# A change to a kernel

A Trainium2 kernel in Tile. Each change is traced through the code before it is run; then its result is given, and at the end why.

## The inputs

From the reference program:

~~~python
kernel_name = 'mk_adaln_d1_jaxref_r8_f4a0f6'
~~~

The reference program's inputs, by name, type and shape:

~~~text
L0_attn_x: float32 [2, 1024, 256]
L0_attn_Wq: float32 [256, 2048]
L0_attn_bq: float32 [2048]
L0_attn_Wk: float32 [256, 2048]
L0_attn_bk: float32 [2048]
L0_attn_Wv: float32 [256, 2048]
L0_attn_bv: float32 [2048]
L0_attn_Wo: float32 [2048, 256]
L0_attn_bo: float32 [256]
L0_ffn_wq_gate: int32 [704, 256]
L0_ffn_s_gate: float32 [704]
L0_ffn_wq_up: int32 [704, 256]
L0_ffn_s_up: float32 [704]
L0_ffn_wq_down: int32 [256, 704]
L0_ffn_s_down: float32 [256]
L0_c: float32 [2, 256]
L0_wmod: float32 [256, 1536]
~~~

## The kernel

This version passes the check below.

~~~python
from contextlib import ExitStack
import numpy as np
import concourse.bass as bass
import concourse.tile as tile
from concourse import mybir
from concourse.bass import ts
from concourse.masks import make_identity
from concourse._compat import with_exitstack
F32 = mybir.dt.float32
I32 = mybir.dt.int32
AF = mybir.ActivationFunctionType
ALU = mybir.AluOpType
PSUM = bass.MemoryType.PSUM
P = 128
B, S, D = 2, 1024, 256
H, DH = 16, 128
HID = 704
NT = S // P
KC = D // P
HG = 2
NG = H // HG
NF = (HID + P - 1) // P
QB = 512
NB = S // QB
EPS = 1e-5
ZERO_POINT = 128.0
SCALE = DH ** -0.5
MASKED = -1e37
FLT_MAX = float(np.finfo(np.float32).max)
@with_exitstack
def adaln_block(ctx: ExitStack, tc: tile.TileContext, a, cos_d, sin_d, out):
    nc = tc.nc
    pool = lambda name, bufs, **k: ctx.enter_context(tc.tile_pool(name=name, bufs=bufs, **k))
    const = pool("const", 1)
    small = pool("small", 6)
    xnp = pool("xn", 4)
    fpool = pool("f", 2)
    ps_a = pool("ps_a", 2, space=PSUM)
    ps_o = pool("ps_o", 1, space=PSUM)
    ps_y = pool("ps_y", 1, space=PSUM)
    ps_sc = pool("ps_sc", 2, space=PSUM)
    x = [const.tile([P, NT, D], F32, name=f"x{b}") for b in range(B)]
    x_d = a["L0_attn_x"]
    rows = xnp.tile([P, D], F32, tag="xn", name="rows")[:48, :P]
    rows_s = const.tile([2 + 2 * NF, P], F32, name="rows_s")
    row_c = xnp.tile([P, D], F32, tag="xn", name="row_c")[: B * KC, :P]
    R_BQ, R_BK, R_BV = 0, 16, 32
    R_SD, R_SG, R_SU = 0, 2, 2 + NF
    full = (HID // P) * P
    wmod = fpool.tile([P, KC, 6 * D], F32, tag="f", name="wmod")
    def load_wmod(eng, c0, c1):
        for k in range(KC):
            eng.dma_start(wmod[:, k, c0:c1], a["L0_wmod"][k * P : (k + 1) * P, c0:c1])
    nc.scalar.dma_start(row_c, a["L0_c"].rearrange("b (k p) -> (b k) p", p=P))
    load_wmod(nc.scalar, 0, 2 * D)
    for t in range(NT):
        nc.sync.dma_start(x[0][:, t, :], x_d[0, ts(t, P), :])
    ident = const.tile([P, P], F32, name="ident")
    make_identity(nc, ident)
    ones = const.tile([P, P], F32, name="ones")
    nc.gpsimd.memset(ones, 1.0)
    warm = const.tile([P, 1], F32, name="warm")
    nc.scalar.activation(warm, ones[:, :1], AF.Silu)
    for r, name in ((R_BQ, "L0_attn_bq"), (R_BK, "L0_attn_bk"), (R_BV, "L0_attn_bv")):
        nc.scalar.dma_start(rows[r : r + H, :], a[name].rearrange("(h p) -> h p", p=P))
    eps_t = const.tile([P, 1], F32, name="eps_t")
    nc.gpsimd.memset(eps_t, EPS)
    mask = const.tile([P, NT, P], F32, name="mask")
    nc.gpsimd.memset(mask, 0.0)
    nc.gpsimd.affine_select(
        out=mask[:, NT - 1, :],
        in_=mask[:, NT - 1, :],
        compare_op=ALU.is_ge,
        fill=MASKED,
        base=0,
        pattern=[[-1, P]],
        channel_multiplier=1,
    )
    nc.gpsimd.memset(rows_s, 0.0)
    cols = const.tile([P, 48], F32, name="cols")
    cols_s = const.tile([P, 2 + 2 * NF], F32, name="cols_s")
    modT = const.tile([P, 4, KC, B], F32, name="modT")
    gate = {
        (n, b): const.tile([P, D], F32, name=f"g{n}{b}") for n in ("a", "b") for b in range(B)
    }
    bo_bc = const.tile([P, D], F32, name="bo_bc")
    bvacc = const.tile([P, D], F32, name="bvacc")
    sc = const.tile([P, B, KC], F32, name="sc")
    def modulation(which):
        pm = ps_a.tile([P, 512], F32, tag="a", name=f"pm{which}")
        for n in range(2):
            m = 3 * (which // 2) + n
            for f in range(KC):
                at = (n * KC + f) * B
                for k in range(KC):
                    nc.tensor.matmul(
                        pm[:, at : at + B],
                        wmod[:, k, m * D + f * P : m * D + (f + 1) * P],
                        sc[:, :, k],
                        start=(k == 0),
                        stop=(k == KC - 1),
                    )
        pms[which] = pm
    pms = {}
    def shift_scale(which):
        nc.vector.tensor_copy(
            modT[:, which : which + 2].rearrange("p n f b -> p (n f b)"),
            pms[which][:, : 2 * KC * B],
        )
        nc.vector.tensor_scalar(modT[:, which + 1], modT[:, which + 1], 1.0, None, ALU.add)
    sc_bcs = []
    def gates(n, b):
        if not sc_bcs:
            t = fpool.tile([P, B, KC, P], F32, tag="f", name="sc_bc")
            for b_ in range(B):
                for k in range(KC):
                    nc.gpsimd.tensor_scalar(t[:, b_, k, :], ones, sc[:, b_, k : k + 1], None, ALU.mult)
            sc_bcs.append(t)
        m = {"a": 2, "b": 5}[n]
        pg = ps_a.tile([P, 512], F32, tag="a", name=f"pg_{n}{b}")
        for k in range(KC):
            nc.tensor.matmul(
                pg[:, :D],
                sc_bcs[0][:, b, k, :],
                wmod[:, k, m * D : (m + 1) * D],
                start=(k == 0),
                stop=(k == KC - 1),
            )
        sgn = xnp.tile([P, D], F32, tag="xn", name=f"sgn_{n}{b}")
        nc.vector.tensor_scalar(sgn, pg[:, :D], 0.0, 2.0, ALU.is_ge, ALU.mult)
        mag = xnp.tile([P, D], F32, tag="xn", name=f"mag_{n}{b}")
        nc.vector.tensor_scalar(mag, pg[:, :D], -1.0, None, ALU.mult)
        nc.vector.scalar_tensor_tensor(mag, pg[:, :D], 0.25, mag, ALU.max, ALU.max)
        nc.vector.scalar_tensor_tensor(gate[n, b], sgn, -1.0, mag, ALU.add, ALU.mult)
    def turn_rows(src, name):
        n = src.shape[0]
        pt = ps_a.tile([P, 512], F32, tag="a", name=f"pt_{name}")
        nc.tensor.transpose(pt[:, :n], src, ident[:n, :n])
        return pt[:, :n]
    hpool = pool("hT", 1)
    wpool = pool("w", 2)
    vpool = pool("v", 2)
    qkpool = pool("qk", 2)
    rot = pool("rot", 2)
    ppool = pool("p", 3)
    ptpool = pool("pT", 1)
    opool = pool("attnT", 2)
    cos_t = hpool.tile([P, S], F32, tag="cs0", name="cos_t")
    sin_t = hpool.tile([P, S], F32, tag="cs1", name="sin_t")
    stats = {}
    def ln_stats(b, name, t):
        if t == 0:
            stats[b, name] = (
                small.tile([P, NT, 2], F32, tag="mv", name=f"mv_{name}{b}", bufs=2),
                small.tile([P, NT], F32, tag="rstd", name=f"rstd_{name}{b}", bufs=2),
            )
        st = small.tile([P, 6], F32, tag="st", name=f"st_{name}{b}_{t}")
        nc.vector.bn_stats(st, x[b][:, t, :])
        nc.vector.bn_aggr(stats[b, name][0][:, t, :], st)
    def ln_sqrt(b, name, t0, t1):
        mv, rstd = stats[b, name]
        nc.scalar.activation(rstd[:, t0:t1], mv[:, t0:t1, 1], AF.Sqrt, bias=eps_t)
    xns = {}
    def ln_scale(b, name, blk):
        mv, rstd = stats[b, name]
        sl = ts(blk, 4)
        nc.vector.reciprocal(rstd[:, sl], rstd[:, sl])
        for t in range(4 * blk, 4 * blk + 4):
            xn = xnp.tile([P, D], F32, tag="xn", name=f"xn_{name}{b}_{t}")
            nc.vector.tensor_scalar(
                xn, x[b][:, t, :], mv[:, t, 0:1], rstd[:, t : t + 1], ALU.subtract, ALU.mult
            )
            xns[b, name, t] = xn
    def ln_turn(b, name, blk, which, dest):
        for f in range(KC):
            pt = ps_a.tile([P, 512], F32, tag="a", name=f"ptx_{name}{b}_{blk}_{f}")
            for j in range(4):
                nc.tensor.transpose(
                    pt[:, ts(j, P)], xns[b, name, 4 * blk + j][:, ts(f, P)], ident
                )
            nc.vector.tensor_scalar(
                dest[:, f, :],
                pt,
                modT[:, which + 1, f, b : b + 1],
                modT[:, which, f, b : b + 1],
                ALU.mult,
                ALU.add,
            )
    wT = {n: const.tile([P, KC, HID], F32, name=f"w{n}T") for n in ("gate", "up")}
    wdT = [const.tile([P, NF, D], F32, name=f"wdT{b}") for b in range(B)]
    deqs = {}
    def ffn_weight_load(n, r_s):
        raw = fpool.tile([P, NF, D], I32, tag="f", name=f"raw_{n}")
        src = a[f"L0_ffn_wq_{n}"]
        nc.scalar.dma_start(raw[:, : NF - 1, :], src[:full].rearrange("(c p) d -> p c d", p=P))
        nc.scalar.dma_start(raw[: HID - full, NF - 1, :], src[full:])
        deq = fpool.tile([P, NF, D], F32, tag="f", name=f"deq_{n}")
        for c in range(NF):
            m = min(P, HID - c * P)
            nc.gpsimd.tensor_scalar(
                deq[:m, c, :],
                raw[:m, c, :],
                -ZERO_POINT,
                cols_s[:m, r_s + c : r_s + c + 1],
                ALU.add,
                ALU.mult,
            )
        deqs[n] = deq
    def ffn_weight_turn(n, k):
        for c0, c1 in ((0, 4), (4, NF)):
            pt = ps_a.tile([P, 512], F32, tag="a", name=f"ptw_{n}{k}{c0}")
            for c in range(c0, c1):
                m = min(P, HID - c * P)
                nc.tensor.transpose(
                    pt[:, (c - c0) * P : (c - c0) * P + m], deqs[n][:m, c, ts(k, P)], ident[:m, :m]
                )
            w = min(c1 * P, HID) - c0 * P
            nc.scalar.copy(wT[n][:, k, c0 * P : c0 * P + w], pt[:, :w])
    def ffn_down_load():
        raw = fpool.tile([P, KC, HID], I32, tag="f", name="raw_down")
        nc.scalar.dma_start(raw, a["L0_ffn_wq_down"].rearrange("(k p) h -> p k h", p=P))
        deq = fpool.tile([P, KC, NF * P], F32, tag="f", name="deq_down")
        nc.gpsimd.memset(deq[:, :, HID:], 0.0)
        for k in range(KC):
            nc.gpsimd.tensor_scalar(
                deq[:, k, :HID],
                raw[:, k, :],
                -ZERO_POINT,
                cols_s[:, R_SD + k : R_SD + k + 1],
                ALU.add,
                ALU.mult,
            )
        deqs["down"] = deq
    def ffn_down_turn(c0):
        pt = ps_a.tile([P, 512], F32, tag="a", name=f"ptw_down{c0}")
        for c in range(c0, c0 + 2):
            for k in range(KC):
                nc.tensor.transpose(
                    pt[:, (c - c0) * D + k * P : (c - c0) * D + (k + 1) * P],
                    deqs["down"][:, k, ts(c, P)],
                    ident,
                )
        for b in range(B):
            nc.vector.tensor_tensor(
                wdT[b][:, c0 : c0 + 2, :],
                pt.rearrange("p (c d) -> p c d", c=2),
                gate["b", b].unsqueeze(1).to_broadcast([P, 2, D]),
                ALU.mult,
            )
    hT = {}
    def load_proj(b, g):
        w = {}
        for n in ("q", "k", "v"):
            t = wpool.tile([P, KC, HG * DH], F32, tag=f"w{n}", name=f"w{n}_{b}{g}")
            nc.sync.dma_start(
                t, a[f"L0_attn_W{n}"][:, ts(g, HG * DH)].rearrange("(k p) n -> p k n", p=P)
            )
            w[n] = t
        weights[b, g] = w
    def load_out(b, g):
        t = wpool.tile([P, HG, D], F32, tag="wo", name=f"wo_{b}{g}")
        nc.sync.dma_start(
            t, a["L0_attn_Wo"][ts(g, HG * DH), :].rearrange("(h p) d -> p h d", p=P)
        )
        if b == 0:
            for h in range(HG):
                c = R_BV + g * HG + h
                bw = small.tile([P, D], F32, tag="bw", name=f"bw_{g}{h}", bufs=2)
                nc.gpsimd.tensor_scalar(bw, t[:, h, :], cols[:, c : c + 1], None, ALU.mult)
                nc.gpsimd.tensor_tensor(bvacc, bvacc, bw, ALU.add)
        for h in range(HG):
            nc.gpsimd.tensor_tensor(t[:, h, :], t[:, h, :], gate["a", b], ALU.mult)
        weights[b, g]["o"] = t
    gbo = {}
    def bias_row():
        pb = ps_y.tile([P, 512], F32, tag="y", name="pbias")
        nc.tensor.matmul(pb[:, :D], ones, bvacc, start=True, stop=True)
        nc.vector.tensor_tensor(bo_bc, pb[:, :D], bo_bc, ALU.add)
        for b in range(B):
            gbo[b] = const.tile([P, D], F32, name=f"gbo{b}")
            nc.gpsimd.tensor_tensor(gbo[b], gate["a", b], bo_bc, ALU.mult)
    def add_bias(b, t):
        nc.gpsimd.tensor_tensor(x[b][:, t, :], x[b][:, t, :], gbo[b], ALU.add)
    vs, qks, outs, dens, rdens, probs, pTs = {}, {}, {}, {}, {}, {}, {}
    weights = {}
    def project_v(b, g, t):
        if t == 0:
            vs[b, g] = vpool.tile([P, NT, HG * DH], F32, tag="v", name=f"v_{b}{g}")
        pv = ps_a.tile([P, 512], F32, tag="a", name=f"pv_{b}{g}{t}")
        for j in range(2):
            n, r = divmod(t + j, QB // P)
            for k in range(KC):
                nc.tensor.matmul(
                    pv[:, ts(j, HG * DH)],
                    hT[b, n][:, k, ts(r, P)],
                    weights[b, g]["v"][:, k, :],
                    start=(k == 0),
                    stop=(k == KC - 1),
                )
        nc.scalar.copy(vs[b, g][:, t : t + 2, :].rearrange("p t d -> p (t d)"), pv)
    def project_qk(u, s, n):
        b, g, h = u
        head = g * HG + h
        if n == 0:
            qks[u, s] = qkpool.tile([P, S], F32, tag=f"{s}T", name=f"{s}T_{b}{g}{h}")
        dst = qks[u, s]
        pq = ps_a.tile([P, 512], F32, tag="a", name=f"p{s}_{b}{g}{h}{n}")
        for k in range(KC):
            nc.tensor.matmul(
                pq,
                weights[b, g][s][:, k, ts(h, DH)],
                hT[b, n][:, k, :],
                start=(k == 0),
                stop=(k == KC - 1),
            )
        c = (R_BQ if s == "q" else R_BK) + head
        sl, half = ts(n, QB), DH // 2
        r1 = rot.tile([P, QB], F32, tag="r1", name=f"r1_{s}{b}{g}{h}{n}")
        for to, of in ((slice(0, half), slice(half, DH)), (slice(half, DH), slice(0, half))):
            nc.scalar.activation(r1[to], pq[of], AF.Identity, bias=cols[of, c : c + 1])
        nc.vector.scalar_tensor_tensor(
            dst[:, sl], pq, cols[:, c : c + 1], cos_t[:, sl], ALU.add, ALU.mult
        )
        nc.gpsimd.tensor_tensor(r1, r1, sin_t[:, sl], ALU.mult)
        nc.gpsimd.tensor_tensor(dst[:, sl], dst[:, sl], r1, ALU.add)
    def score(u, i):
        b, g, h = u
        tag = f"{b}{g}{h}{i}"
        qT, kT = qks[u, "q"], qks[u, "k"]
        L = (i + 1) * P
        if i == 0:
            dens[u] = small.tile([P, NT], F32, tag="den", name=f"den_{tag}", bufs=3)
            rdens[u] = small.tile([P, NT], F32, tag="rden", name=f"rden_{tag}", bufs=3)
        ps = ps_sc.tile([P, S], F32, tag="sc", name=f"ps_{tag}")
        for c in range(0, L, 512):
            e = min(L, c + 512)
            nc.tensor.matmul(ps[:, c:e], qT[:, ts(i, P)], kT[:, c:e], start=True, stop=True)
        nmax = small.tile([P, 1], F32, tag="nmax", name=f"nmax_{tag}")
        nc.vector.tensor_tensor_reduce(
            ps[:, :L],
            ps[:, :L],
            mask[:, NT - 1 - i :, :].rearrange("p t k -> p (t k)"),
            -SCALE,
            FLT_MAX,
            ALU.add,
            ALU.min,
            nmax,
        )
        return ps, nmax
    def expo(u, i, ps, nmax):
        b, g, h = u
        tag = f"{b}{g}{h}{i}"
        L = (i + 1) * P
        p = ppool.tile([P, S], F32, tag="p", name=f"p_{tag}")
        nc.scalar.activation(
            p[:, :L], ps[:, :L], AF.Exp, bias=nmax, scale=-1.0, accum_out=dens[u][:, i : i + 1]
        )
        probs[u, i] = p
    t32 = [const.tile([P, 4, 4, 4 * (j + 1), 32], F32, name=f"t32_{j}") for j in range(NB)]
    def turned(u, i):
        b, g, h = u
        blk, j = divmod(i, 4)
        p = probs.pop((u, i))
        nc.vector.transpose(
            t32[blk][:, :, j, : i + 1, :].rearrange("p c k b -> p k c b"),
            p[:, : (i + 1) * P].rearrange("p (k c a) -> p k c a", c=4, a=32),
        )
        if j < 3:
            return
        pT = ptpool.tile(
            [P, 4, 4, 4 * (blk + 1), 32], F32, tag=f"pT{blk}", name=f"pT_{b}{g}{h}{blk}"
        )
        pTs[u, blk] = pT
        for c in range(4):
            for r in range(4):
                nc.sync.dma_start(pT[ts(c, 32), r], t32[blk][ts(r, 32), c])
    pos = {}
    def values(u, blk, k0, k1):
        b, g, h = u
        if blk == 0 and k0 == 0:
            outs[u] = opool.tile([P, S], F32, tag="o", name=f"o_{b}{g}{h}")
        if k0 == 0:
            pos[u, blk] = ps_o.tile([P, 512], F32, tag="o", name=f"po_{b}{g}{h}{blk}")
        po = pos[u, blk]
        last = 4 * blk + 3
        pT = pTs[u, blk].rearrange("p r i k b -> p i r k b")
        for k in range(k0, k1):
            off = max(0, k - 4 * blk)
            nc.tensor.matmul(
                po[:, off * P :],
                vs[b, g][:, k, ts(h, DH)],
                pT[:, off:, :, k, :],
                start=(k == 0),
                stop=(k == last),
            )
        if k1 == last + 1:
            nc.scalar.copy(outs[u][:, ts(blk, QB)], po)
    def project_out(u, t):
        b, g, h = u
        if t % 4 == 0:
            nc.vector.reciprocal(rdens[u][:, t : t + 4], dens[u][:, t : t + 4])
        py = ps_y.tile([P, 512], F32, tag="y", name=f"py_{b}{g}{h}{t}")
        nc.tensor.matmul(
            py[:, :D], outs[u][:, ts(t, P)], weights[b, g]["o"][:, h, :], start=True, stop=True
        )
        nc.vector.scalar_tensor_tensor(
            x[b][:, t, :], py[:, :D], rdens[u][:, t : t + 1], x[b][:, t, :], ALU.mult, ALU.add
        )
    h2s, gTs = {}, {}
    def new_h2(b, blk):
        tag = (f"hT{blk}", f"cs{blk}")[b]
        h2s[b, blk] = hpool.tile([P, KC, QB], F32, tag=tag, name=f"h2_{b}{blk}")
        return h2s[b, blk]
    def hidden(b, blk, c):
        if c == 0:
            gTs[b, blk] = fpool.tile([P, NF, QB], F32, tag="f", name=f"gT_{b}{blk}")
        m = min(P, HID - c * P)
        pg = ps_sc.tile([P, S], F32, tag="sc", name=f"pgu_{b}{blk}{c}")
        for j, n in enumerate(("gate", "up")):
            for k in range(KC):
                nc.tensor.matmul(
                    pg[:m, ts(j, QB)],
                    wT[n][:, k, c * P : c * P + m],
                    h2s[b, blk][:, k, :],
                    start=(k == 0),
                    stop=(k == KC - 1),
                )
        sg = ppool.tile([P, QB], F32, tag="p", name=f"sg_{b}{blk}{c}")
        nc.scalar.activation(sg[:m], pg[:m, :QB], AF.Silu)
        nc.vector.tensor_tensor(gTs[b, blk][:m, c, :], sg[:m], pg[:m, QB:], ALU.mult)
    def down(b, blk, j):
        t = blk * 4 + j
        pd = ps_y.tile([P, 512], F32, tag="y", name=f"pd_{b}{t}")
        for c in range(NF):
            m = min(P, HID - c * P)
            nc.tensor.matmul(
                pd[:, :D],
                gTs[b, blk][:m, c, ts(j, P)],
                wdT[b][:m, c, :],
                start=(c == 0),
                stop=(c == NF - 1),
            )
        yo = rot.tile([P, D], F32, tag="r1", name=f"yo_{b}{t}")
        nc.vector.tensor_tensor(yo, pd[:, :D], x[b][:, t, :], ALU.add)
        nc.sync.dma_start(out[b, ts(t, P), :], yo)
    units = [(b, g, h) for b in range(B) for g in range(NG) for h in range(HG)]
    N = len(units)
    def extras(n, i):
        if n == 0 and i in (4, 6):
            gates("a", i // 2 - 2)
            if i == 4:
                load_out(0, 0)
        if n == 1 and i in (1, 4):
            gates("b", i // 4)
        if n == 1 and i == 7:
            modulation(2)
            shift_scale(2)
        if n == 2 and i == 1:
            nc.vector.tensor_copy(cols_s, turn_rows(rows_s, "rows_s"))
        if n == 2 and i == 4:
            nc.gpsimd.dma_start(
                x[1], x_d[1].rearrange("(t p) d -> p t d", p=P)
            )
        if n == 3 and i == 2:
            ffn_weight_load("gate", R_SG)
        if n == 4 and i in (1, 5):
            ffn_weight_turn("gate", i // 4)
        if n == 5 and i == 2:
            ffn_weight_load("up", R_SU)
        if n == 6 and i in (1, 5):
            ffn_weight_turn("up", i // 4)
        if n == 7 and i == 2:
            ffn_down_load()
        if n == 8 and i in (1, 3, 5):
            ffn_down_turn(i - 1)
        if n == 13:
            ln_stats(1, "a", i)
        if n == 14 and i == 1:
            ln_sqrt(1, "a", 0, NT)
        if n == 14 and i in (3, 6):
            ln_scale(1, "a", i // 3 - 1)
        if n == 14 and i in (5, 7):
            blk = i // 2 - 2
            hT[1, blk] = hpool.tile([P, KC, QB], F32, tag=f"hT{blk}", name=f"hT1_{blk}")
            ln_turn(1, "a", blk, 0, hT[1, blk])
        if n == 14 and i == 2:
            bias_row()
        if n == 15:
            add_bias(0, i)
        if n == 20:
            add_bias(1, i)
        if n == 28:
            ln_stats(0, "b", i)
        if n == 29 and i == 1:
            ln_sqrt(0, "b", 0, NT)
        if n == 30 and i in (4, 6):
            ln_scale(0, "b", i // 2 - 2)
        if n == 30 and i in (5, 7):
            blk = i // 2 - 2
            ln_turn(0, "b", blk, 2, new_h2(0, blk))
    with tc.manual_schedule():
        load_proj(0, 0)
        for t_d, t in ((cos_d, cos_t), (sin_d, sin_t)):
            nc.scalar.dma_start(t[:, :QB], t_d[:, :QB])
        pc = turn_rows(row_c, "row_c")
        nc.scalar.activation(sc.rearrange("p b k -> p (b k)"), pc, AF.Silu)
        for t in range(4):
            ln_stats(0, "a", t)
        ln_sqrt(0, "a", 0, 4)
        modulation(0)
        pr = turn_rows(rows, "rows")
        for t in range(4, 6):
            ln_stats(0, "a", t)
        ln_scale(0, "a", 0)
        for blk in range(NB):
            hT[0, blk] = hpool.tile([P, KC, QB], F32, tag=f"hT{blk}", name=f"hT0_{blk}")
        shift_scale(0)
        nc.vector.tensor_copy(cols, pr)
        ln_turn(0, "a", 0, 0, hT[0, 0])
        for s in ("q", "k"):
            project_qk(units[0], s, 0)
        for t in range(6, NT):
            ln_stats(0, "a", t)
        ln_sqrt(0, "a", 4, NT)
        ln_scale(0, "a", 1)
        ln_turn(0, "a", 1, 0, hT[0, 1])
        for t_d, t in ((cos_d, cos_t), (sin_d, sin_t)):
            nc.sync.dma_start(t[:, QB:], t_d[:, QB:])
        load_wmod(nc.sync, 2 * D, 6 * D)
        for s in ("q", "k"):
            project_qk(units[0], s, 1)
        for t in (0, 2):
            project_v(0, 0, t)
        nc.gpsimd.memset(bvacc, 0.0)
        for t in t32:
            nc.gpsimd.memset(t, 0.0)
        nc.gpsimd.dma_start(rows_s[R_SD : R_SD + 2, :], a["L0_ffn_s_down"].rearrange("(k p) -> k p", p=P))
        for r, name in ((R_SG, "L0_ffn_s_gate"), (R_SU, "L0_ffn_s_up")):
            nc.gpsimd.dma_start(rows_s[r : r + NF - 1, :], a[name][:full].rearrange("(k p) -> k p", p=P))
            nc.gpsimd.dma_start(
                rows_s[r + NF - 1 : r + NF, : HID - full],
                a[name][full:].rearrange("(k p) -> k p", k=1),
            )
        nc.gpsimd.dma_start(
            bo_bc, a["L0_attn_bo"].rearrange("(o d) -> o d", o=1).to_broadcast([P, D])
        )
        for n, u in enumerate(units):
            b, g, h = u
            prev = units[n - 1] if n else None
            nxt = units[n + 1] if n + 1 < N else None
            nb, ng = (b, g + 1) if g + 1 < NG else (b + 1, 0)
            more = nb < B
            for i in range(NT):
                ps, nmax = score(u, i)
                if i >= 1:
                    turned(u, i - 1)
                elif prev:
                    turned(prev, NT - 1)
                expo(u, i, ps, nmax)
                if i < 4 and n > 1:
                    project_out(units[n - 2], 4 + i)
                if i >= 4 and prev:
                    project_out(prev, i - 4)
                if i in (1, 3, 4, 6) and nxt:
                    project_qk(nxt, *{1: ("q", 0), 3: ("k", 0), 4: ("q", 1), 6: ("k", 1)}[i])
                if i in (5, 6) and prev:
                    values(prev, 1, 4 * (i - 5), 4 * (i - 4))
                if i == 7:
                    values(u, 0, 0, 4)
                if i in (0, 2):
                    if h == 0:
                        project_v(b, g, 4 + i)
                    elif more:
                        project_v(nb, ng, i)
                extras(n, i)
                if i == 3 and h == 0 and more:
                    load_proj(nb, ng)
                if i == 5 and h == 1 and more:
                    load_out(nb, ng)
        u, prev = units[-1], units[-2]
        turned(u, 7)
        for c in range(4):
            hidden(0, 0, c)
            project_out(prev, 4 + c)
            project_out(u, c)
        values(u, 1, 0, 8)
        hidden(0, 0, 4)
        for t in range(4, NT):
            project_out(u, t)
            if t == 5:
                hidden(0, 0, 5)
        hidden(0, 1, 0)
        for t in range(NT):
            ln_stats(1, "b", t)
        ln_sqrt(1, "b", 0, NT)
        ln_scale(1, "b", 0)
        for c in range(1, NF):
            hidden(0, 1, c)
            if c < 5:
                down(0, 0, c - 1)
        ln_turn(1, "b", 0, 2, new_h2(1, 0))
        ln_scale(1, "b", 1)
        for c in range(NF):
            hidden(1, 0, c)
            if c in (1, 2, 3, 4):
                down(0, 1, c - 1)
        ln_turn(1, "b", 1, 2, new_h2(1, 1))
        for c in range(NF):
            hidden(1, 1, c)
            if c in (1, 2, 3, 4):
                down(1, 0, c - 1)
        for j in range(4):
            down(1, 1, j)
_INS = [
    "L0_attn_x", "L0_attn_Wq", "L0_attn_bq", "L0_attn_Wk", "L0_attn_bk", "L0_attn_Wv",
    "L0_attn_bv", "L0_attn_Wo", "L0_attn_bo", "L0_ffn_wq_gate", "L0_ffn_s_gate",
    "L0_ffn_wq_up", "L0_ffn_s_up", "L0_ffn_wq_down", "L0_ffn_s_down", "L0_c", "L0_wmod",
]
def _rotary_tables():
    f = np.float32
    inv = f(1.0) / f(10000.0) ** (np.arange(0, DH, 2, dtype=f) / f(DH))
    pos = np.outer(np.arange(S, dtype=f), inv).T
    cos, sin = np.cos(pos), np.sin(pos)
    return (
        np.ascontiguousarray(np.concatenate([cos, cos]).astype(f)),
        np.ascontiguousarray(np.concatenate([-sin, sin]).astype(f)),
    )
def kernel(**inputs):
    import concourse.bacc as bacc
    from concourse.bass_utils import run_bass_kernel_spmd
    nc = bacc.Bacc(
        "TRN2", target_bir_lowering=False, num_devices=1, dynamic_dma_scratch_size=4096
    )
    arrays, args = {}, {}
    def given(name, v):
        v = np.ascontiguousarray(v)
        arrays[name] = v
        return nc.dram_tensor(name, v.shape, mybir.dt.from_np(v.dtype), kind="ExternalInput").ap()
    for name in _INS:
        args[name] = given(f"in_{name}", inputs[name])
    cos, sin = _rotary_tables()
    cos_d, sin_d = given("rotary_cos", cos), given("rotary_sin", sin)
    out = nc.dram_tensor("out_0", (B, S, D), F32, kind="ExternalOutput").ap()
    with tile.TileContext(nc) as tc:
        adaln_block(tc, args, cos_d, sin_d, out)
    r = run_bass_kernel_spmd(nc, [arrays], core_ids=[0])
    return r.results[0]["out_0"]
~~~

## The check

Each version is built for the chip and then run in the instruction-level simulator with its race detector on. The run must end, and the outputs must be finite and agree with the reference within bounds. A version can fail by a data race, a semaphore race, a deadlock, NaN or inf, wrong values, a read of memory that it has not written, or a refusal by the build. The simulator fills memory that was never written with NaN and refuses most reads of bytes that still belong to an earlier tile. Tile gives a tile its slot at its first write; tiles of one tag take their slots in the order in which the code first writes them, while other ready work may be reordered; a deadlock over slots is found when the kernel is built.

## Change 1, to the kernel above

~~~diff
--- before.py
+++ after.py
@@ -48,13 +48,13 @@
     R_SD, R_SG, R_SU = 0, 2, 2 + NF
     full = (HID // P) * P
     wmod = fpool.tile([P, KC, 6 * D], F32, tag="f", name="wmod")
-    def load_wmod(eng, c0, c1):
-        for k in range(KC):
-            eng.dma_start(wmod[:, k, c0:c1], a["L0_wmod"][k * P : (k + 1) * P, c0:c1])
+    def load_x(b, t, eng):
+        eng.dma_start(x[b][:, t, :], x_d[b, ts(t, P), :])
     nc.scalar.dma_start(row_c, a["L0_c"].rearrange("b (k p) -> (b k) p", p=P))
-    load_wmod(nc.scalar, 0, 2 * D)
-    for t in range(NT):
-        nc.sync.dma_start(x[0][:, t, :], x_d[0, ts(t, P), :])
+    for k in range(KC):
+        load_x(0, 2 * k, nc.sync)
+        load_x(0, 2 * k + 1, nc.sync)
+        nc.sync.dma_start(wmod[:, k, : 2 * D], a["L0_wmod"][k * P : (k + 1) * P, : 2 * D])
     ident = const.tile([P, P], F32, name="ident")
     make_identity(nc, ident)
     ones = const.tile([P, P], F32, name="ones")
@@ -62,7 +62,7 @@
     warm = const.tile([P, 1], F32, name="warm")
     nc.scalar.activation(warm, ones[:, :1], AF.Silu)
     for r, name in ((R_BQ, "L0_attn_bq"), (R_BK, "L0_attn_bk"), (R_BV, "L0_attn_bv")):
-        nc.scalar.dma_start(rows[r : r + H, :], a[name].rearrange("(h p) -> h p", p=P))
+        nc.gpsimd.dma_start(rows[r : r + H, :], a[name].rearrange("(h p) -> h p", p=P))
     eps_t = const.tile([P, 1], F32, name="eps_t")
     nc.gpsimd.memset(eps_t, EPS)
     mask = const.tile([P, NT, P], F32, name="mask")
@@ -86,36 +86,34 @@
     bo_bc = const.tile([P, D], F32, name="bo_bc")
     bvacc = const.tile([P, D], F32, name="bvacc")
     sc = const.tile([P, B, KC], F32, name="sc")
-    def modulation(which):
-        pm = ps_a.tile([P, 512], F32, tag="a", name=f"pm{which}")
+    pms = {}
+    def modulation(which, k, pool, tag):
+        pm = pool.tile([P, 512], F32, tag=tag, name=f"pm{which}{k}")
         for n in range(2):
             m = 3 * (which // 2) + n
             for f in range(KC):
                 at = (n * KC + f) * B
-                for k in range(KC):
-                    nc.tensor.matmul(
-                        pm[:, at : at + B],
-                        wmod[:, k, m * D + f * P : m * D + (f + 1) * P],
-                        sc[:, :, k],
-                        start=(k == 0),
-                        stop=(k == KC - 1),
-                    )
-        pms[which] = pm
-    pms = {}
+                nc.tensor.matmul(
+                    pm[:, at : at + B],
+                    wmod[:, k, m * D + f * P : m * D + (f + 1) * P],
+                    sc[:, :, k],
+                    start=True,
+                    stop=True,
+                )
+        pms[which, k] = pm
     def shift_scale(which):
-        nc.vector.tensor_copy(
-            modT[:, which : which + 2].rearrange("p n f b -> p (n f b)"),
-            pms[which][:, : 2 * KC * B],
-        )
+        both = modT[:, which : which + 2].rearrange("p n f b -> p (n f b)")
+        nc.vector.tensor_copy(both, pms[which, 0][:, : 2 * KC * B])
+        nc.vector.tensor_tensor(both, both, pms[which, 1][:, : 2 * KC * B], ALU.add)
         nc.vector.tensor_scalar(modT[:, which + 1], modT[:, which + 1], 1.0, None, ALU.add)
     sc_bcs = []
+    def spread():
+        t = fpool.tile([P, B, KC, P], F32, tag="f", name="sc_bc")
+        for b in range(B):
+            for k in range(KC):
+                nc.gpsimd.tensor_scalar(t[:, b, k, :], ones, sc[:, b, k : k + 1], None, ALU.mult)
+        sc_bcs.append(t)
     def gates(n, b):
-        if not sc_bcs:
-            t = fpool.tile([P, B, KC, P], F32, tag="f", name="sc_bc")
-            for b_ in range(B):
-                for k in range(KC):
-                    nc.gpsimd.tensor_scalar(t[:, b_, k, :], ones, sc[:, b_, k : k + 1], None, ALU.mult)
-            sc_bcs.append(t)
         m = {"a": 2, "b": 5}[n]
         pg = ps_a.tile([P, 512], F32, tag="a", name=f"pg_{n}{b}")
         for k in range(KC):
@@ -161,11 +159,12 @@
         mv, rstd = stats[b, name]
         nc.scalar.activation(rstd[:, t0:t1], mv[:, t0:t1, 1], AF.Sqrt, bias=eps_t)
     xns = {}
-    def ln_scale(b, name, blk):
+    def ln_scale(b, name, blk, part=range(4)):
         mv, rstd = stats[b, name]
         sl = ts(blk, 4)
-        nc.vector.reciprocal(rstd[:, sl], rstd[:, sl])
-        for t in range(4 * blk, 4 * blk + 4):
+        if 0 in part:
+            nc.vector.reciprocal(rstd[:, sl], rstd[:, sl])
+        for t in (4 * blk + j for j in part):
             xn = xnp.tile([P, D], F32, tag="xn", name=f"xn_{name}{b}_{t}")
             nc.vector.tensor_scalar(
                 xn, x[b][:, t, :], mv[:, t, 0:1], rstd[:, t : t + 1], ALU.subtract, ALU.mult
@@ -186,36 +185,37 @@
                 ALU.mult,
                 ALU.add,
             )
-    wT = {n: const.tile([P, KC, HID], F32, name=f"w{n}T") for n in ("gate", "up")}
+    wT = {n: const.tile([P, KC, full], F32, name=f"w{n}T") for n in ("gate", "up")}
+    w_last = const.tile([P, KC, P], F32, name="w_lastT")
     wdT = [const.tile([P, NF, D], F32, name=f"wdT{b}") for b in range(B)]
-    deqs = {}
-    def ffn_weight_load(n, r_s):
-        raw = fpool.tile([P, NF, D], I32, tag="f", name=f"raw_{n}")
-        src = a[f"L0_ffn_wq_{n}"]
-        nc.scalar.dma_start(raw[:, : NF - 1, :], src[:full].rearrange("(c p) d -> p c d", p=P))
-        nc.scalar.dma_start(raw[: HID - full, NF - 1, :], src[full:])
-        deq = fpool.tile([P, NF, D], F32, tag="f", name=f"deq_{n}")
-        for c in range(NF):
+    raws, deqs = {}, {}
+    def ffn_weight_load(n, c):
+        if c == 0:
+            raws[n] = fpool.tile([P, NF, D], I32, tag="f", name=f"raw_{n}")
+        m = min(P, HID - c * P)
+        nc.scalar.dma_start(raws[n][:m, c, :], a[f"L0_ffn_wq_{n}"][c * P : c * P + m])
+    def ffn_weight_scale(n, c):
+        if c == 0:
+            deqs[n] = fpool.tile([P, NF, D], F32, tag="f", name=f"deq_{n}")
+        m = min(P, HID - c * P)
+        r = (R_SG if n == "gate" else R_SU) + c
+        nc.gpsimd.tensor_scalar(
+            deqs[n][:m, c, :], raws[n][:m, c, :], -ZERO_POINT, cols_s[:m, r : r + 1], ALU.add, ALU.mult
+        )
+    def ffn_weight_turn(n, k, c0):
+        pt = ps_a.tile([P, 512], F32, tag="a", name=f"ptw_{n}{k}{c0}")
+        c1 = min(c0 + 4, NF)
+        for c in range(c0, c1):
             m = min(P, HID - c * P)
-            nc.gpsimd.tensor_scalar(
-                deq[:m, c, :],
-                raw[:m, c, :],
-                -ZERO_POINT,
-                cols_s[:m, r_s + c : r_s + c + 1],
-                ALU.add,
-                ALU.mult,
-            )
-        deqs[n] = deq
-    def ffn_weight_turn(n, k):
-        for c0, c1 in ((0, 4), (4, NF)):
-            pt = ps_a.tile([P, 512], F32, tag="a", name=f"ptw_{n}{k}{c0}")
-            for c in range(c0, c1):
-                m = min(P, HID - c * P)
-                nc.tensor.transpose(
-                    pt[:, (c - c0) * P : (c - c0) * P + m], deqs[n][:m, c, ts(k, P)], ident[:m, :m]
-                )
-            w = min(c1 * P, HID) - c0 * P
-            nc.scalar.copy(wT[n][:, k, c0 * P : c0 * P + w], pt[:, :w])
+            nc.tensor.transpose(
+                pt[:, (c - c0) * P : (c - c0) * P + m], deqs[n][:m, c, ts(k, P)], ident[:m, :m]
+            )
+        w = min(c1 * P, full) - c0 * P
+        nc.scalar.copy(wT[n][:, k, c0 * P : c0 * P + w], pt[:, :w])
+        if c1 == NF:
+            m = HID - full
+            at = 0 if n == "gate" else m
+            nc.scalar.copy(w_last[:, k, at : at + m], pt[:, w : w + m])
     def ffn_down_load():
         raw = fpool.tile([P, KC, HID], I32, tag="f", name="raw_down")
         nc.scalar.dma_start(raw, a["L0_ffn_wq_down"].rearrange("(k p) h -> p k h", p=P))
@@ -248,15 +248,19 @@
                 ALU.mult,
             )
     hT = {}
+    def new_hT(b, blk):
+        hT[b, blk] = hpool.tile([P, KC, QB], F32, tag=f"hT{blk}", name=f"hT{b}_{blk}")
+        return hT[b, blk]
+    def load_w(b, g, n):
+        t = wpool.tile([P, KC, HG * DH], F32, tag=f"w{n}", name=f"w{n}_{b}{g}")
+        nc.sync.dma_start(
+            t, a[f"L0_attn_W{n}"][:, ts(g, HG * DH)].rearrange("(k p) n -> p k n", p=P)
+        )
+        weights[b, g][n] = t
     def load_proj(b, g):
-        w = {}
+        weights[b, g] = {}
         for n in ("q", "k", "v"):
-            t = wpool.tile([P, KC, HG * DH], F32, tag=f"w{n}", name=f"w{n}_{b}{g}")
-            nc.sync.dma_start(
-                t, a[f"L0_attn_W{n}"][:, ts(g, HG * DH)].rearrange("(k p) n -> p k n", p=P)
-            )
-            w[n] = t
-        weights[b, g] = w
+            load_w(b, g, n)
     def load_out(b, g):
         t = wpool.tile([P, HG, D], F32, tag="wo", name=f"wo_{b}{g}")
         nc.sync.dma_start(
@@ -273,7 +277,7 @@
         weights[b, g]["o"] = t
     gbo = {}
     def bias_row():
-        pb = ps_y.tile([P, 512], F32, tag="y", name="pbias")
+        pb = ps_a.tile([P, 512], F32, tag="a", name="pbias")
         nc.tensor.matmul(pb[:, :D], ones, bvacc, start=True, stop=True)
         nc.vector.tensor_tensor(bo_bc, pb[:, :D], bo_bc, ALU.add)
         for b in range(B):
@@ -395,11 +399,18 @@
             )
         if k1 == last + 1:
             nc.scalar.copy(outs[u][:, ts(blk, QB)], po)
-    def project_out(u, t):
+    banks = [(ps_y, "y"), (ps_o, "o"), (ps_a, "a"), (ps_a, "a")]
+    turn = [0]
+    def bank(name):
+        pool, tag = banks[turn[0] % 4]
+        turn[0] += 1
+        return pool.tile([P, 512], F32, tag=tag, name=name)
+    def project_out(u, t, late=False):
         b, g, h = u
         if t % 4 == 0:
             nc.vector.reciprocal(rdens[u][:, t : t + 4], dens[u][:, t : t + 4])
-        py = ps_y.tile([P, 512], F32, tag="y", name=f"py_{b}{g}{h}{t}")
+        name = f"py_{b}{g}{h}{t}"
+        py = bank(name) if late else ps_y.tile([P, 512], F32, tag="y", name=name)
         nc.tensor.matmul(
             py[:, :D], outs[u][:, ts(t, P)], weights[b, g]["o"][:, h, :], start=True, stop=True
         )
@@ -411,26 +422,37 @@
         tag = (f"hT{blk}", f"cs{blk}")[b]
         h2s[b, blk] = hpool.tile([P, KC, QB], F32, tag=tag, name=f"h2_{b}{blk}")
         return h2s[b, blk]
-    def hidden(b, blk, c):
+    def hidden(b, blk, c, late=True):
         if c == 0:
             gTs[b, blk] = fpool.tile([P, NF, QB], F32, tag="f", name=f"gT_{b}{blk}")
-        m = min(P, HID - c * P)
-        pg = ps_sc.tile([P, S], F32, tag="sc", name=f"pgu_{b}{blk}{c}")
-        for j, n in enumerate(("gate", "up")):
+        last = c == NF - 1
+        if late:
+            pg = ps_sc.tile([P, S], F32, tag="sc", name=f"pgu_{b}{blk}{c}")
+            pgs = [pg[:, ts(j, QB)] for j in range(2)]
+        else:
+            pgs = [
+                ps_a.tile([P, 512], F32, tag="a", name=f"pgu_{b}{blk}{c}{j}") for j in range(2 - last)
+            ]
+        for pg, n in zip(pgs, ("gate",) if last else ("gate", "up")):
             for k in range(KC):
                 nc.tensor.matmul(
-                    pg[:m, ts(j, QB)],
-                    wT[n][:, k, c * P : c * P + m],
+                    pg,
+                    w_last[:, k, :] if last else wT[n][:, k, ts(c, P)],
                     h2s[b, blk][:, k, :],
                     start=(k == 0),
                     stop=(k == KC - 1),
                 )
         sg = ppool.tile([P, QB], F32, tag="p", name=f"sg_{b}{blk}{c}")
-        nc.scalar.activation(sg[:m], pg[:m, :QB], AF.Silu)
-        nc.vector.tensor_tensor(gTs[b, blk][:m, c, :], sg[:m], pg[:m, QB:], ALU.mult)
+        if last:
+            m = HID - full
+            nc.scalar.activation(sg[m:], pgs[0][:m], AF.Silu)
+            nc.vector.tensor_tensor(gTs[b, blk][:m, c, :], sg[m:], pgs[0][m:], ALU.mult)
+        else:
+            nc.scalar.activation(sg, pgs[0], AF.Silu)
+            nc.vector.tensor_tensor(gTs[b, blk][:, c, :], sg, pgs[1], ALU.mult)
     def down(b, blk, j):
         t = blk * 4 + j
-        pd = ps_y.tile([P, 512], F32, tag="y", name=f"pd_{b}{t}")
+        pd = bank(f"pd_{b}{t}")
         for c in range(NF):
             m = min(P, HID - c * P)
             nc.tensor.matmul(
@@ -453,37 +475,40 @@
         if n == 1 and i in (1, 4):
             gates("b", i // 4)
         if n == 1 and i == 7:
-            modulation(2)
+            for k in range(KC):
+                modulation(2, k, ps_a, "a")
             shift_scale(2)
         if n == 2 and i == 1:
             nc.vector.tensor_copy(cols_s, turn_rows(rows_s, "rows_s"))
-        if n == 2 and i == 4:
-            nc.gpsimd.dma_start(
-                x[1], x_d[1].rearrange("(t p) d -> p t d", p=P)
-            )
-        if n == 3 and i == 2:
-            ffn_weight_load("gate", R_SG)
-        if n == 4 and i in (1, 5):
-            ffn_weight_turn("gate", i // 4)
-        if n == 5 and i == 2:
-            ffn_weight_load("up", R_SU)
-        if n == 6 and i in (1, 5):
-            ffn_weight_turn("up", i // 4)
-        if n == 7 and i == 2:
+        if n == 2:
+            load_x(1, i, nc.gpsimd)
+        for name, n0 in (("gate", 3), ("up", 6)):
+            if n == n0 and i < NF:
+                ffn_weight_load(name, i)
+            if n == n0 and 0 < i <= NF:
+                ffn_weight_scale(name, i - 1)
+            if n in (n0 + 1, n0 + 2) and i in (5, 7):
+                ffn_weight_turn(name, n - n0 - 1, 2 * (i - 5))
+        if n == 9 and i == 2:
             ffn_down_load()
-        if n == 8 and i in (1, 3, 5):
-            ffn_down_turn(i - 1)
+        if (n, i) in ((10, 5), (10, 7), (11, 5)):
+            ffn_down_turn(4 * (n - 10) + i - 5)
         if n == 13:
             ln_stats(1, "a", i)
         if n == 14 and i == 1:
             ln_sqrt(1, "a", 0, NT)
-        if n == 14 and i in (3, 6):
-            ln_scale(1, "a", i // 3 - 1)
-        if n == 14 and i in (5, 7):
-            blk = i // 2 - 2
-            hT[1, blk] = hpool.tile([P, KC, QB], F32, tag=f"hT{blk}", name=f"hT1_{blk}")
-            ln_turn(1, "a", blk, 0, hT[1, blk])
-        if n == 14 and i == 2:
+        for m, b, name in ((14, 1, "a"), (30, 0, "b")):
+            if n == m and 2 <= i < 6:
+                ln_scale(b, name, 0, (i - 2,))
+            if n == m and i in (6, 7):
+                if i == 6:
+                    dest = new_hT(1, 0) if b else new_h2(0, 0)
+                    ln_turn(b, name, 0, 0 if b else 2, dest)
+                ln_scale(b, name, 1, ((0, 1), (2, 3))[i - 6])
+            if n == m + 1 and i == 0:
+                dest = new_hT(1, 1) if b else new_h2(0, 1)
+                ln_turn(b, name, 1, 0 if b else 2, dest)
+        if n == 14 and i == 5:
             bias_row()
         if n == 15:
             add_bias(0, i)
@@ -493,50 +518,55 @@
             ln_stats(0, "b", i)
         if n == 29 and i == 1:
             ln_sqrt(0, "b", 0, NT)
-        if n == 30 and i in (4, 6):
-            ln_scale(0, "b", i // 2 - 2)
-        if n == 30 and i in (5, 7):
-            blk = i // 2 - 2
-            ln_turn(0, "b", blk, 2, new_h2(0, blk))
     with tc.manual_schedule():
-        load_proj(0, 0)
+        pc = turn_rows(row_c, "row_c")
+        nc.scalar.activation(sc.rearrange("p b k -> p (b k)"), pc, AF.Silu)
+        weights[0, 0] = {}
+        load_w(0, 0, "q")
+        load_w(0, 0, "k")
         for t_d, t in ((cos_d, cos_t), (sin_d, sin_t)):
             nc.scalar.dma_start(t[:, :QB], t_d[:, :QB])
-        pc = turn_rows(row_c, "row_c")
-        nc.scalar.activation(sc.rearrange("p b k -> p (b k)"), pc, AF.Silu)
+        for t in range(4, NT):
+            load_x(0, t, nc.sync)
+        load_w(0, 0, "v")
+        for t_d, t in ((cos_d, cos_t), (sin_d, sin_t)):
+            nc.sync.dma_start(t[:, QB:], t_d[:, QB:])
+        for k in range(KC):
+            nc.sync.dma_start(
+                wmod[:, k, 2 * D :], a["L0_wmod"][k * P : (k + 1) * P, 2 * D :]
+            )
+        spread()
+        nc.gpsimd.memset(bvacc, 0.0)
+        for t in t32:
+            nc.gpsimd.memset(t, 0.0)
         for t in range(4):
             ln_stats(0, "a", t)
         ln_sqrt(0, "a", 0, 4)
-        modulation(0)
+        for k in range(KC):
+            modulation(0, k, *((ps_y, "y"), (ps_o, "o"))[k])
         pr = turn_rows(rows, "rows")
-        for t in range(4, 6):
-            ln_stats(0, "a", t)
         ln_scale(0, "a", 0)
-        for blk in range(NB):
-            hT[0, blk] = hpool.tile([P, KC, QB], F32, tag=f"hT{blk}", name=f"hT0_{blk}")
         shift_scale(0)
         nc.vector.tensor_copy(cols, pr)
-        ln_turn(0, "a", 0, 0, hT[0, 0])
-        for s in ("q", "k"):
-            project_qk(units[0], s, 0)
-        for t in range(6, NT):
+        ln_turn(0, "a", 0, 0, new_hT(0, 0))
+        for t in range(4, NT):
             ln_stats(0, "a", t)
         ln_sqrt(0, "a", 4, NT)
         ln_scale(0, "a", 1)
-        ln_turn(0, "a", 1, 0, hT[0, 1])
-        for t_d, t in ((cos_d, cos_t), (sin_d, sin_t)):
-            nc.sync.dma_start(t[:, QB:], t_d[:, QB:])
-        load_wmod(nc.sync, 2 * D, 6 * D)
+        for s in ("q", "k"):
+            project_qk(units[0], s, 0)
+        ln_turn(0, "a", 1, 0, new_hT(0, 1))
         for s in ("q", "k"):
             project_qk(units[0], s, 1)
         for t in (0, 2):
             project_v(0, 0, t)
-        nc.gpsimd.memset(bvacc, 0.0)
-        for t in t32:
-            nc.gpsimd.memset(t, 0.0)
-        nc.gpsimd.dma_start(rows_s[R_SD : R_SD + 2, :], a["L0_ffn_s_down"].rearrange("(k p) -> k p", p=P))
+        nc.gpsimd.dma_start(
+            rows_s[R_SD : R_SD + 2, :], a["L0_ffn_s_down"].rearrange("(k p) -> k p", p=P)
+        )
         for r, name in ((R_SG, "L0_ffn_s_gate"), (R_SU, "L0_ffn_s_up")):
-            nc.gpsimd.dma_start(rows_s[r : r + NF - 1, :], a[name][:full].rearrange("(k p) -> k p", p=P))
+            nc.gpsimd.dma_start(
+                rows_s[r : r + NF - 1, :], a[name][:full].rearrange("(k p) -> k p", p=P)
+            )
             nc.gpsimd.dma_start(
                 rows_s[r + NF - 1 : r + NF, : HID - full],
                 a[name][full:].rearrange("(k p) -> k p", k=1),
@@ -572,6 +602,8 @@
                         project_v(b, g, 4 + i)
                     elif more:
                         project_v(nb, ng, i)
+                if not nxt and 1 <= i < 7:
+                    hidden(0, 0, i - 1, late=False)
                 extras(n, i)
                 if i == 3 and h == 0 and more:
                     load_proj(nb, ng)
@@ -580,31 +612,30 @@
         u, prev = units[-1], units[-2]
         turned(u, 7)
         for c in range(4):
-            hidden(0, 0, c)
-            project_out(prev, 4 + c)
-            project_out(u, c)
+            hidden(0, 1, c)
+            project_out(prev, 4 + c, late=True)
+            project_out(u, c, late=True)
         values(u, 1, 0, 8)
-        hidden(0, 0, 4)
+        hidden(0, 1, 4)
         for t in range(4, NT):
-            project_out(u, t)
-            if t == 5:
-                hidden(0, 0, 5)
-        hidden(0, 1, 0)
+            project_out(u, t, late=True)
+        hidden(0, 1, 5)
         for t in range(NT):
             ln_stats(1, "b", t)
         ln_sqrt(1, "b", 0, NT)
+        down(0, 0, 0)
         ln_scale(1, "b", 0)
-        for c in range(1, NF):
-            hidden(0, 1, c)
-            if c < 5:
-                down(0, 0, c - 1)
+        down(0, 0, 1)
+        down(0, 0, 2)
         ln_turn(1, "b", 0, 2, new_h2(1, 0))
+        down(0, 0, 3)
         ln_scale(1, "b", 1)
         for c in range(NF):
             hidden(1, 0, c)
+            if c == 0:
+                ln_turn(1, "b", 1, 2, new_h2(1, 1))
             if c in (1, 2, 3, 4):
                 down(0, 1, c - 1)
-        ln_turn(1, "b", 1, 2, new_h2(1, 1))
         for c in range(NF):
             hidden(1, 1, c)
             if c in (1, 2, 3, 4):
~~~

### Trace

1. Hunks in order.
- Loads: x[0] tiles 0-3 and `wmod[..., :2D]` go on sync. `rows` goes on gpsimd.
- `modulation(which, k, pool, tag)`: one bank per k, summed in `shift_scale`. `spread()` fills `sc_bc` (tag "f").
- `ln_scale` takes a `part`.
- `wT` shrinks to 640 columns. New `w_last` [128,2,128].
- FFN weight load, scale and turn are split by chunk.
- `new_hT` and `load_w` are added. `bias_row` moves to ps_a.
- `bank()` rotates over y, o, a, a.
- `hidden` uses `w_last` for c=5, and ps_a tiles when `late=False`.
- `extras` is retimed, the prologue reordered, and the tail moves hidden(0,0) into unit 31.

2. Startup loads. KC=2 gives t=0,1, then 2,3. The prologue loads 4..7, so x[0] is whole. x[1] gets t=i for i=0..7 at n=2, and its first read is `ln_stats(1,"a",i)` at n=13. `wmod` columns 0:512 and 512:1536 cover all 1536. `modulation(0)` reads m=0,1, which is columns 0:512.

3. Modulation. `at` runs 0,2,4,6, each column pair is written by a single start=True, stop=True matmul, and k=0 and k=1 land in different tiles. Could a later start clear an open group? No group stays open, since the sum over k is now `tensor_tensor(both, both, pms[which, 1]...)`. That instruction has one PSUM input, within the Trainium skill's PSUM limit of one PSUM tensor input for VectorE. In the prologue ps_y and ps_o hold these tiles until `shift_scale`; meanwhile `pr` uses ps_a. At n=1, i=7 both ps_a slots are taken by pm20 and pm21, and `shift_scale(2)` follows at once. Earlier ps_a tiles (`project_qk`, `gates`) already have their readers issued, so the slots come free.

4. Tag "xn", 4 slots. `row_c` and `rows` take two, and both are read by `turn_rows` before `ln_scale(0,"a",0)` needs four. At n=14, i=2..5 writes xn 0..3; i=6 runs `ln_turn` first and then scales 4,5; i=7 scales 6,7; n=15, i=0 turns them. Never more than four live. `if 0 in part` gives one reciprocal per block: part (0,) at i=2 and (0,1) at i=6; the others skip it. The square root for all eight is at i=1. n=30 has the same shape.

5. hT slots. Does `new_hT(1,0)` at n=14, i=6 wait on a later reader of hT[0,0]? Unit 15's q and k block 0 projections are at i=1 and 3; `project_v(0,7,4|6)` reads block 1 (divmod(4,4)=(1,0)). The k block 1 projection at i=6 precedes `extras`. So tag hT0 is free at i=6, and hT1 at n=15, i=0. Readers of the new ones: `project_v(1,0,0)` at n=15, i=0 reads block 0, already turned; block 1 is first read at i=4. For n=30/31, hT[1,0] ends at n=30, i=3 and hT[1,1] at n=30, i=6; h2(0,1) starts at n=31, i=0. cs0 and cs1 are last read by unit 31's projections at n=30, and h2(1,*) comes in the tail.

6. Tag "f", 2 slots. wmod and sc_bc are live until n=1, i=7 and i=4. raw_gate starts at n=3, i=0 and deq_gate at i=1. Loads c=0..5 are at i=0..5, scales c=i-1 at i=1..6, so each chunk is loaded one trip before it is scaled. Turns are at n=4,5. raw_up at n=6, i=0 takes raw_gate's slot (last read n=3, i=6); deq_up at i=1 takes deq_gate's (last turn n=5, i=7). Up turns are at n=7,8; down loads at n=9; down turns at (10,5)→0, (10,7)→2, (11,5)→4. Then gT_00 at n=31 and gT_01 in the tail. gT_10 is first written in hidden(1,0,0), after down(0,0,0..3). gT_11 comes after down(0,1,3). No cycle.

7. `w_last`. Turn at c0=4: chunks 4 and 5 fill pt columns 0:128 and 128:192; w=min(768,640)-512=128. wT gets 512:640, and w_last gets pt[:,128:192] at 0:64 (gate) or 64:128 (up). Both k are written. At c0=0, w=512. All 128 columns are written before n=31. `c1 == NF` holds only for c0=4.

8. `hidden`, c=5. One 128-column matmul group puts gate rows at partitions 0-63 and up rows at 64-127. `activation(sg[m:], pgs[0][:m])` crosses by 64, the same move as `r1[to], pq[of]`. The multiply reads sg[64:128] and PSUM 64:128, and writes gT[:64]. Is the partition offset illegal? Both inputs start at 64 and only one is SBUF, so neither the two-SBUF-input quadrant hazard nor the two-PSUM rule applies; starts are on 32-boundaries. The unwritten half sg[:64] is never read. `down` reads gT[:64] and wdT[:64] for c=5. Values match the old product.

9. `late=False` in unit 31. Two ps_a tiles for c<5, one for c=5 (`2 - last` is 1). There is no `project_qk` (nxt is None) and no `project_v` (more false), so both slots suffice. With `late`, `zip` stops at "gate", and the unwritten second bank is never read. Tag "p" has 3 slots: p_{i} lives to the next `turned`, and sg is short.

10. `bank()`. Turn 1 takes tag "o" for project_out(u,0); is `po` still open there? values(u,0,0,4) at i=7 closed with its copy, and values(u,1,0,8) opens after eight uses and closes within the call. In the tail `ln_turn` takes ps_a one tile at a time, with readers issued immediately. Each pd/py is read by the next Vector instruction.

11. `bias_row` at n=14, i=5: the last load_out(0,7) is at n=13, i=5, so bvacc is complete; add_bias starts at n=15, after the scales of x[1]. bvacc's memset precedes load_out(0,0) at n=0, i=4. `sc` is written before `spread()` and before the modulation. `weights[0,0] = {}` precedes all three `load_w`.

12. Space. wT loses 2×512 B per partition, w_last adds 1024 B: net zero. PSUM pools are unchanged at 2+1+1+4=8 banks.

13. Tail. `ln_stats(1,"b")` follows every project_out of unit 31. h2(1,1) is turned after hidden(1,0,0) and read by hidden(1,1,*). down(0,0) needs gT_00, whose six chunks end at n=31, i=6.

14. Weighing: no fault found. The riskiest new access is the packed last chunk, closed by `at = 0 if n == "gate" else m` together with `sg[m:]` and `pgs[0][m:]`. The forecast is a pass; what remains is an unseen builder rule on the 64-partition shift of the Vector multiply.

Verdict before the run: it passes the check (chance of passing: 88 in 100).

### Result

The version passed the check. It also gave the right result on a Trainium2 chip.

## Why change 1 passed

A near version deadlocked:

~~~text
DeadlockException: Deadlock detected!
Tile deq_up_1398 (needed by I-1399, InstTensorScalarPtr from kernel.py::205) is waiting for a slot of tag 'f' of pool 'f' (bufs=2); all of that tag's slots are held by deq_gate_978, raw_up_1375.
Tile r1_k0301_1528 (needed by I-1529, InstActivation from kernel.py::327) is waiting for a slot of tag 'r1' of pool 'rot' (bufs=2); all of that tag's slots are held by r1_k0300_1432, r1_q0301_1472.
Tile po_0210_1552 (needed by I-1553, InstMatmult from kernel.py::396) is waiting for a slot of tag 'o' of pool 'ps_o' (bufs=1); all of that tag's slots are held by po_0201_1491.
[cut]
~~~

From that version to this one (the hunks that bear on the fault; one other is left out):

~~~diff
--- before.py
+++ after.py
@@ -87,27 +87,24 @@
     bvacc = const.tile([P, D], F32, name="bvacc")
     sc = const.tile([P, B, KC], F32, name="sc")
-    def modulation(which, half=()):
-        if which not in pms:
-            pms[which] = ps_a.tile([P, 512], F32, tag="a", name=f"pm{which}")
-        pm = pms[which]
+    pms = {}
+    def modulation(which, k, pool, tag):
+        pm = pool.tile([P, 512], F32, tag=tag, name=f"pm{which}{k}")
         for n in range(2):
             m = 3 * (which // 2) + n
             for f in range(KC):
                 at = (n * KC + f) * B
-                for k in range(KC) if not half else half:
-                    nc.tensor.matmul(
-                        pm[:, at : at + B],
-                        wmod[:, k, m * D + f * P : m * D + (f + 1) * P],
-                        sc[:, :, k],
-                        start=(k == 0),
-                        stop=(k == KC - 1),
-                    )
+                nc.tensor.matmul(
+                    pm[:, at : at + B],
+                    wmod[:, k, m * D + f * P : m * D + (f + 1) * P],
+                    sc[:, :, k],
+                    start=True,
+                    stop=True,
+                )
+        pms[which, k] = pm
     def shift_scale(which):
-        nc.vector.tensor_copy(
-            modT[:, which : which + 2].rearrange("p n f b -> p (n f b)"),
-            pms[which][:, : 2 * KC * B],
-        )
+        both = modT[:, which : which + 2].rearrange("p n f b -> p (n f b)")
+        nc.vector.tensor_copy(both, pms[which, 0][:, : 2 * KC * B])
+        nc.vector.tensor_tensor(both, both, pms[which, 1][:, : 2 * KC * B], ALU.add)
         nc.vector.tensor_scalar(modT[:, which + 1], modT[:, which + 1], 1.0, None, ALU.add)
-    pms = {}
     sc_bcs = []
     def spread():
@@ -485,5 +483,5 @@
         if n == 2:
             load_x(1, i, nc.gpsimd)
-        for name, n0 in (("gate", 3), ("up", 5)):
+        for name, n0 in (("gate", 3), ("up", 6)):
             if n == n0 and i < NF:
                 ffn_weight_load(name, i)
@@ -492,8 +490,8 @@
             if n in (n0 + 1, n0 + 2) and i in (5, 7):
                 ffn_weight_turn(name, n - n0 - 1, 2 * (i - 5))
-        if n == 7 and i == 2:
+        if n == 9 and i == 2:
             ffn_down_load()
-        if (n, i) in ((8, 5), (8, 7), (9, 5)):
-            ffn_down_turn(4 * (n - 8) + i - 5)
+        if (n, i) in ((10, 5), (10, 7), (11, 5)):
+            ffn_down_turn(4 * (n - 10) + i - 5)
         if n == 13:
             ln_stats(1, "a", i)
@@ -511,5 +509,5 @@
                 dest = new_hT(1, 1) if b else new_h2(0, 1)
                 ln_turn(b, name, 1, 0 if b else 2, dest)
-        if n == 13 and i == 5:
+        if n == 14 and i == 5:
             bias_row()
         if n == 15:
@@ -546,5 +544,5 @@
         ln_sqrt(0, "a", 0, 4)
         for k in range(KC):
-            modulation(0, (k,))
+            modulation(0, k, *((ps_y, "y"), (ps_o, "o"))[k])
         pr = turn_rows(rows, "rows")
         ln_scale(0, "a", 0)
~~~

The easiest place to break is tag "f", which has two slots. In this version `("up", 6)` puts the first write of raw_up at n=6, i=0 and of deq_up at n=6, i=1. The gate turns run at n=4 and n=5, ending at n=5, i=7, so deq_gate has had its last read. The down load at n=9 likewise follows the last up turn at n=8, i=7.

The near version had `("up", 5)`. deq_up is first written at n=5, i=1, while deq_gate is still to be read by the turns at n=5, i=5 and i=7. The message says this: deq_up waits, and the slots are held by deq_gate and raw_up. The r1 and po entries are likely its consequences. The deciding rule, two slots held until the last reader while `tc.manual_schedule()` keeps each engine in written order, comes from the code's `fpool = pool("f", 2)` and `with tc.manual_schedule():` and the message. Its `n == 7 and i == 2` down load would meet the same conflict with deq_up, read until n=7, i=7 (not run).

Two value faults lay behind the deadlock (not run). Per the Trainium skill's PSUM page, each start clears the bank's bits, so splitting k across `modulation(0, (k,))` loses the k=0 sums of every column pair but the last one started; separate tiles with `start=True` avoid that. `bias_row()` at n=13, i=5 ran before `load_out(nb, ng)` of group 7; n=14 follows it.

The trace in hindsight. The forecast was right. Step 6 decided it: it put the last gate turn at n=5, i=7 and deq_up at n=6, i=1, exactly the order the near version lacked. Step 3 closed the split accumulation and step 11 the completeness of bvacc. The doubt left in step 14, a builder rule on the 64-partition shift of the Vector multiply, is settled: the build accepted it, and the chip run gave the right result. No step rested on left-out lines.

To carry over. When work that shares a two-slot tag is spread over more loop trips, write down the trip of each tile's last read and of the next tile's first write, and check that the later stage's start moved with them. When a PSUM accumulation is split by k across several column ranges of one bank, check which starts clear the bits of sums still open.
